# A change to a kernel

A Trainium2 kernel in raw Bass. Each change is traced through the code before it is run; then its result is given, and at the end why.

## The inputs

From the reference program:

~~~python
kernel_name = 'mk_conv_preact_d2_conv_nhwc768_r2_3e757d'
~~~

The reference program's inputs, by name, type and shape:

~~~text
x: float32 [4, 32, 32, 384]
L0_conv_in_proj_w: float32 [384, 384]
L0_conv_conv_w: float32 [192, 1, 3, 3]
L0_conv_conv_b: float32 [192]
L0_conv_x_proj_w: float32 [4, 56, 192]
L0_conv_dt_projs_w: float32 [4, 192, 24]
L0_conv_dt_projs_b: float32 [4, 192]
L0_conv_A_logs: float32 [768, 16]
L0_conv_Ds: float32 [768]
L0_conv_out_norm_g: float32 [192]
L0_conv_out_norm_b: float32 [192]
L0_conv_out_proj_w: float32 [384, 192]
L1_conv_router_w: float32 [4, 384]
L1_conv_router_b: float32 [4]
L1_conv_fc1_w: float32 [4, 96, 384]
L1_conv_fc1_b: float32 [4, 96]
L1_conv_fc2_w: float32 [4, 384, 96]
L1_conv_fc2_b: float32 [4, 384]
~~~

## The kernel

This version passes the check below. Parts that the changes do not touch are left out, as marked.

~~~python
from contextlib import ExitStack
import concourse.bass as bass
from concourse import mybir
F32 = mybir.dt.float32
BF16 = mybir.dt.bfloat16
ALU = mybir.AluOpType
ACT = mybir.ActivationFunctionType
AX_X = mybir.AxisListType.X
P = 128
BATCH = 4
HW = 32
L = HW * HW
C = 384
NC = C // P
DI = 192
HALF = DI - P
N = 16
R = 24
DIRS = 4
KIND = 3
PAIRS = BATCH // 2
TT = L // P
PAD = HW + 2
EXPERTS = 4
HID = 96
BANK = 512
PIECES = 3
PR = 32
UNIT = N
GROUP = 2 * UNIT
GROUPS = PAIRS * 2 * KIND
RING = 4
LAG = 3
LN2 = 0.693147
LOG_MAX = 80.0
def need(eng, semaphore, value):
    if isinstance(value, int) and value <= 0:
        return
    eng.wait_ge(semaphore, value)
def halves():
    return [slice(q * BANK, (q + 1) * BANK) for q in range(L // BANK)]
def head(nc, d):
    with ExitStack() as ctx:
        def sb(name, shape, dt=F32):
            return ctx.enter_context(nc.sbuf_tensor("h_" + name, shape, dt))
        def sem(name):
            return ctx.enter_context(nc.semaphore("h_" + name))
        eye = sb("eye", [P, P])
        win = sb("win", [P, NC, C])
        wx = sb("wx", [P, DIRS * KIND, P])
        gavg = sb("gavg", [P, NC * NC, P])
        conv_p = sb("conv_p", [P, KIND, 10])
        xin = sb("xin", [P, 2, TT, C])
        xt = sb("xt", [P, 2, NC, L])
# ... lines 55 to 73 left out
        big = [ctx.enter_context(nc.psum_tensor(f"h_big{i}", [P, L], F32)) for i in range(2)]
        pz = [ctx.enter_context(nc.psum_tensor(f"h_pz{i}", [P, BANK], F32)) for i in range(2)]
        pst = ctx.enter_context(nc.psum_tensor("h_pst", [P, BANK], F32))
# ... lines 77 to 102 left out
        def xd(pair, k):
            return pair * DIRS + k
        @block.sync
        def _(sp):
            for t, src in ((eye, d["eye"]), (win, d["win"]), (gavg, d["gavg"]), (wx, d["wx"]), (conv_p, d["conv_p"])):
                sp.dma_start(t[:], src).then_inc(weights_in, 16)
            for b in range(BATCH):
                if b >= 2:
                    sp.wait_ge(turned, NC * (b - 1))
                sp.dma_start(xin[:, b % 2], d["x"][b].rearrange("(t p) c -> p t c", p=P)).then_inc(x_in[b], 16)
            for pair in range(PAIRS):
                for b in (2 * pair, 2 * pair + 1):
                    sp.wait_ge(xt_ready, NC * (b + 1))
                    sp.dma_start(d["xt"][b].rearrange("c p l -> p c l"), xt[:, b % 2]).then_inc(xt_out[b], 16)
                sp.wait_ge(z_ready, TT * (pair + 1))
                sp.dma_start(d["sz"][pair], zt[:]).then_inc(z_out, 16)
                sp.wait_ge(xc_ready, KIND * (pair + 1))
                sp.dma_start(d["u"][pair, 0].rearrange("t p l -> p t l"), xc[:]).then_inc(u_out, 16)
                sp.wait_ge(xct_ready, KIND * (pair + 1))
                sp.dma_start(d["u"][pair, 1].rearrange("t p l -> p t l"), xct[:]).then_inc(u_out, 16)
                for k in range(DIRS):
                    i = xd(pair, k)
                    sp.wait_ge(lo_ready, i + 1)
                    for piece, t in enumerate((hi, mid, lo)):
                        for m in range(2):
                            sp.dma_start(d["bc"][pair, k, m, piece * PR:(piece + 1) * PR], t[m * PR:(m + 1) * PR, i % 2])\
                              .then_inc(bc_out[i % 2], 16)
                    sp.dma_start(d["dts"][pair, k], dts[2 * PR:P, i % 2]).then_inc(bc_out[i % 2], 16)
            for b in range(BATCH):
                sp.wait_ge(xt_out[b], 16)
            sp.wait_ge(z_out, 16 * PAIRS)
            sp.wait_ge(u_out, 32 * PAIRS)
            for i in range(2):
                sp.wait_ge(bc_out[i], 16 * 7 * PAIRS * DIRS // 2)
        @block.tensor
        def _(pe):
            pe.wait_ge(weights_in, 16 * 5)
            def transposes(pair):
                for b in (2 * pair, 2 * pair + 1):
                    pe.wait_ge(x_in[b], 16)
                    for c in range(NC):
                        i = b * NC + c
                        if b % 2 == 0 and c < 2:
                            if pair:
                                pe.wait_ge(xpad_ready, KIND * pair)
                        else:
                            pe.wait_ge(xt_ready, i - 1)
                        for t in range(TT):
                            mm = pe.transpose(big[i % 2][:, t * P:(t + 1) * P], xin[:, b % 2, t, c * P:(c + 1) * P], eye[:])
                        mm.then_inc(turned, 1)
            def group_stats(pair):
                for b in (2 * pair, 2 * pair + 1):
                    for step, src in ((0, mv), (1, chan_var)):
                        pe.wait_ge(stats, 2 * b + step + 1)
                        for co in range(NC):
                            for ci in range(NC):
                                rhs = mv[:, b, ci, 0:1] if step == 0 else chan_var[:, b, ci:ci + 1]
                                col = (b * 2 + step) * NC + co
                                mm = pe.matmul(pst[:, col:col + 1], gavg[:, ci * NC + co], rhs,
                                               start=(ci == 0), stop=(ci == NC - 1))
                        mm.then_inc(sums, 1)
            def in_proj(pair):
                pe.wait_ge(xn_ready, 2 * (pair + 1))
                pe.wait_ge(xt_ready, NC * 2 * (pair + 1))
                if pair:
                    pe.wait_ge(rest_ready, DIRS * pair)
                for kind in range(KIND):
                    i = pair * KIND + kind
# ... lines 171 to 214 left out
        def _(act):
            def copy_xt(pair):
                for b in (2 * pair, 2 * pair + 1):
                    for c in range(NC):
                        i = b * NC + c
                        act.wait_ge(turned, i + 1)
                        if b >= 2:
                            act.wait_ge(xt_out[b - 2], 16)
                            act.wait_ge(xn_ready, b - 1)
                        nc.scalar.copy(xt[:, b % 2, c], big[i % 2][:]).then_inc(xt_ready, 1)
            def root(pair):
                for b in (2 * pair, 2 * pair + 1):
                    act.wait_ge(sums, 2 * b + 2)
                    nc.scalar.activation(std[:, b], pst[:, (b * 2 + 1) * NC:(b * 2 + 2) * NC], ACT.Sqrt,
                                         bias=eps[:]).then_inc(std_ready, 1)
            def fill_xpad(pair):
                act.wait_ge(borders, 1)
                for kind in range(KIND):
                    act.wait_ge(xh_done, pair * KIND + kind + 1)
                    need(act, conv_step, pair * KIND * 9)
                    nc.scalar.copy(xpad[:, kind, 1:HW + 1, 1:HW + 1], big[kind % 2][:].rearrange("p (h w) -> p h w", h=HW))\
                      .then_inc(xpad_ready, 1)
            def silu_z(pair):
                for t in range(TT):
                    i = pair * TT + t
                    act.wait_ge(z_done, i + 1)
                    need(act, z_out, 16 * pair)
                    nc.scalar.activation(zt[:, t], pz[i % 2][:, 0:2 * DI], ACT.Silu).then_inc(z_ready, 1)
            def silu_conv(pair):
                for kind in range(KIND):
                    act.wait_ge(conv_step, (pair * KIND + kind + 1) * 9)
                    need(act, u_out, 32 * pair)
                    need(act, xct_ready, KIND * pair)
                    need(act, xd_done, DIRS * pair)
                    nc.scalar.activation(xc[:, kind], acc[:, kind], ACT.Silu, bias=conv_p[:, kind, 9:10]).then_inc(xc_ready, 1)
            def split(pair):
                for k in range(DIRS):
                    i = xd(pair, k)
                    src = big[k % 2]
                    act.wait_ge(xd_done, i + 1)
                    need(act, bc_out[i % 2], 16 * 7 * (i // 2))
                    nc.scalar.copy(dts[2 * PR:P, i % 2], src[2 * PR:P, :])
                    nc.scalar.copy(hi[:, i % 2], src[0:2 * PR, :]).then_inc(hi_ready, 1)
                    act.wait_ge(rest_ready, i + 1)
                    nc.scalar.copy(mid[:, i % 2], rest[:]).then_inc(mid_ready, 1)
            act.wait_ge(weights_in, 16 * 5)
            copy_xt(0)
            root(0)
            fill_xpad(0)
            silu_z(0)
            copy_xt(1)
            silu_conv(0)
            root(1)
            split(0)
            fill_xpad(1)
            silu_z(1)
            silu_conv(1)
            split(1)
        @block.vector
        def _(dve):
            chain = ctx.enter_context(nc.semaphore("h_chain"))
            links = [0]
            def link(ins):
                links[0] += 1
                ins.then_inc(chain, 1)
                dve.wait_ge(chain, links[0])
            link(nc.vector.memset(eps[:], 1e-5))
            def normalise(pair):
                for b in (2 * pair, 2 * pair + 1):
                    for c in range(NC):
                        dve.wait_ge(xt_ready, b * NC + c + 1)
                        for h, q in enumerate(halves()):
                            last = nc.vector.bn_stats(st[:, c, h], xt[:, b % 2, c, q])
                        link(last)
                        last = nc.vector.bn_aggr(mv[:, b, c], st[:, c].rearrange("p a s -> p (a s)"))
                    last.then_inc(stats, 1)
                    dve.wait_ge(stats, 2 * b + 1)
                    dve.wait_ge(sums, 2 * b + 1)
                    link(nc.vector.tensor_copy(gmean[:, b], pst[:, b * 2 * NC:(b * 2 + 1) * NC]))
                    link(nc.vector.tensor_tensor(dev[:, b], mv[:, b, :, 0], gmean[:, b], ALU.subtract))
                    link(nc.vector.tensor_tensor(dev[:, b], dev[:, b], dev[:, b], ALU.mult))
                    nc.vector.tensor_tensor(chan_var[:, b], mv[:, b, :, 1], dev[:, b], ALU.add).then_inc(stats, 1)
                    dve.wait_ge(std_ready, b + 1)
                    link(nc.vector.reciprocal(rstd[:, b], std[:, b]))
                    need(dve, z_done, TT * pair)
                    for c in range(NC):
                        last = nc.vector.tensor_scalar(xn[:, b % 2, c], xt[:, b % 2, c], gmean[:, b, c:c + 1],
                                                       rstd[:, b, c:c + 1], ALU.subtract, ALU.mult)
                    last.then_inc(xn_ready, 1)
            def convolve(pair):
                for kind in range(KIND):
                    dve.wait_ge(xpad_ready, pair * KIND + kind + 1)
                    need(dve, xc_ready, KIND * pair)
                    out = acc[:, kind].rearrange("p (h w) -> p h w", h=HW)
                    for tap in range(9):
                        view = xpad[:, kind, tap // 3:tap // 3 + HW, tap % 3:tap % 3 + HW]
                        w = conv_p[:, kind, tap:tap + 1]
                        at = (pair * KIND + kind) * 9 + tap
                        if tap == 0:
                            nc.vector.tensor_scalar(out, view, w, None, ALU.mult).then_inc(conv_step, 1)
                        else:
                            dve.wait_ge(conv_step, at)
                            nc.vector.scalar_tensor_tensor(out, view, w, out, ALU.mult, ALU.add).then_inc(conv_step, 1)
            def split(pair):
                for k in range(DIRS):
                    i = xd(pair, k)
                    dve.wait_ge(hi_ready, i + 1)
                    need(dve, lo_ready, i)
                    nc.vector.tensor_tensor(rest[:], big[k % 2][0:2 * PR, :], hi[:, i % 2], ALU.subtract).then_inc(rest_ready, 1)
                    dve.wait_ge(mid_ready, i + 1)
                    nc.vector.tensor_tensor(lo[:, i % 2], rest[:], mid[:, i % 2], ALU.subtract).then_inc(lo_ready, 1)
            dve.wait_ge(weights_in, 16 * 5)
            normalise(0)
            convolve(0)
            normalise(1)
            split(0)
            convolve(1)
            split(1)
        @block.gpsimd
        def _(pool):
            nc.gpsimd.memset(xpad[:], 0.0).then_inc(borders, 1)
            for pair in range(PAIRS):
                for kind in range(KIND):
                    pool.wait_ge(xc_ready, pair * KIND + kind + 1)
                    need(pool, u_out, 32 * pair)
                    need(pool, xd_done, DIRS * pair)
                    nc.gpsimd.tensor_copy(xct[:, kind].rearrange("p (w h) -> p h w", w=HW),
                                          xc[:, kind].rearrange("p (h w) -> p h w", h=HW)).then_inc(xct_ready, 1)
def scan(nc, d):
    with ExitStack() as ctx:
        def sb(name, shape, dt=F32):
            return ctx.enter_context(nc.sbuf_tensor("s_" + name, shape, dt))
        def sem(name):
            return ctx.enter_context(nc.semaphore("s_" + name))
        eye = sb("eye", [P, P])
        bc = sb("bc", [PIECES * PR, 2, 2, L], BF16)
        pick = sb("pick", [PIECES * PR, 2, N * P], BF16)
        dtr = sb("dtr", [2 * PR, 2, L])
        wdt = sb("wdt", [2 * PR, 2, P])
        par = sb("par", [P, 2, N + 3])
        u = sb("u", [P, 2, L])
        amin = sb("amin", [P, 2, N])
        aexp = sb("aexp", [P, 2, N])
        aneg = sb("aneg", [P, 2, N])
        dt_ = sb("dt", [P, 2, L])
        dtu = sb("dtu", [P, 2, L])
        ez = sb("ez", [P, L])
        rz = sb("rz", [P, L])
        lz = sb("lz", [P, L])
        qz = sb("qz", [P, L])
        a = sb("a", [P, RING, L])
        h = sb("h", [P, RING, L])
        hc = sb("hc", [P, RING, L])
        crow = sb("crow", [P, RING, L])
        dsum = sb("dsum", [P, 1])
        yout = sb("yout", [P, L])
        pb = ctx.enter_context(nc.psum_tensor("s_pb", [P, 2, L], F32))
        pc = ctx.enter_context(nc.psum_tensor("s_pc", [P, L], F32))
        py = ctx.enter_context(nc.psum_tensor("s_py", [P, L], F32))
        eye_in = sem("eye_in")
        loads = [sem(f"loads{i}") for i in range(2)]
        b_row = sem("b_row")
        c_row = sem("c_row")
        crow_ready = sem("crow_ready")
        a_ready = sem("a_ready")
        b_ready = sem("b_ready")
        h_ready = sem("h_ready")
        hc_ready = sem("hc_ready")
        y_added = sem("y_added")
        y_taken = sem("y_taken")
        y_stored = sem("y_stored")
        z_done = sem("z_done")
        z_taken = sem("z_taken")
        e_ready = sem("e_ready")
        l_ready = sem("l_ready")
        q_ready = sem("q_ready")
        s_ready = sem("s_ready")
        s2_ready = sem("s2_ready")
        s3_ready = sem("s3_ready")
        dt_ready = sem("dt_ready")
        dtu_ready = sem("dtu_ready")
        amin_ready = sem("amin_ready")
        aexp_ready = sem("aexp_ready")
        a_neg_ready = sem("a_neg_ready")
        dsum_ready = sem("dsum_ready")
        block = ctx.enter_context(nc.Block())
        def groups(eng, body):
            body(0, False)
            with eng.Fori(1, GROUPS - 1) as g:
                body(g, False)
            body(GROUPS - 1, True)
        def flow(s):
            return slice(None, None, -1) if s else slice(None)
        @block.sync
        def _(sp):
            sp.dma_start(eye[:], d["eye"]).then_inc(eye_in, 16)
            def load(s, pair, orient, kind):
                k = orient + 2 * s
                for dst, src in (
                    (bc[:, s, 0], d["bc_flat"][bass.ds((pair * DIRS + k) * 2, 1)]),
                    (bc[:, s, 1], d["bc_flat"][bass.ds((pair * DIRS + k) * 2 + 1, 1)]),
                    (pick[:, s], d["pick"][bass.ds(kind, 1)]),
                    (dtr[:, s], d["dts_flat"][bass.ds(pair * DIRS + k, 1)]),
                    (wdt[:, s], d["wdt"][bass.ds(k * KIND + kind, 1)]),
                    (par[:, s], d["par"][bass.ds(k * KIND + kind, 1)]),
                    (u[:, s], d["u_flat"][bass.ds((pair * 2 + orient) * KIND + kind, 1)]),
                ):
                    sp.dma_start(dst, src.rearrange("a p l -> p (a l)")).then_inc(loads[s], 16)
            for s in range(2):
                load(s, 0, 0, 0)
            with sp.Fori(1, GROUPS) as g:
                for s in range(2):
                    sp.wait_ge(h_ready, g * GROUP - GROUP + (s + 1) * UNIT)
                    sp.wait_ge(c_row, g * GROUP - GROUP + (s + 1) * UNIT)
                    if s == 1:
                        sp.wait_ge(y_taken, g)
                        sp.dma_start(d["y_flat"][bass.ds(g - 1, 1)].rearrange("a p l -> p (a l)"), yout[:]).then_inc(y_stored, 16)
                    po = g // KIND
                    load(s, po // 2, po % 2, g % KIND)
            sp.wait_ge(y_taken, GROUPS)
            sp.dma_start(d["y_flat"][bass.ds(GROUPS - 1, 1)].rearrange("a p l -> p (a l)"), yout[:]).then_inc(y_stored, 16)
            sp.wait_ge(y_stored, 16 * GROUPS)
        LOADED = 16 * 7
        @block.tensor
        def _(pe):
            def dt_product(g, s):
                pe.wait_ge(loads[s], (g + 1) * LOADED)
                for q in halves():
                    mm = pe.matmul(pc[:, q], wdt[:, s], dtr[:, s, q], start=True, stop=True)
                mm.then_inc(z_done, 1)
            def add_y(g, j):
                step = g * GROUP + j
                n = j % GROUP
                pe.wait_ge(hc_ready, step + 1)
                if n == 0:
                    need(pe, y_taken, g)
                for q in halves():
                    mm = pe.matmul(py[:, q], eye[:], hc[:, n % RING, q], start=(n == 0), stop=(n == GROUP - 1))
                mm.then_inc(y_added, 1)
            def body(g, last):
                for j in range(GROUP):
                    s, n = j // UNIT, j % UNIT
                    step = g * GROUP + j
                    if n == 0:
                        pe.wait_ge(loads[s], (g + 1) * LOADED)
                    need(pe, h_ready, step - 1)
                    for q in halves():
                        mm = pe.matmul(pb[:, j % 2, q], pick[:, s, n * P:(n + 1) * P], bc[:, s, 0, q], start=True, stop=True)
                    mm.then_inc(b_row, 1)
                    need(pe, crow_ready, step)
                    if n == 5 and not (last and s == 1):
                        pe.wait_ge(z_taken, g * 2 + s + 2)
                    for q in halves():
                        mm = pe.matmul(pc[:, q], pick[:, s, n * P:(n + 1) * P], bc[:, s, 1, q], start=True, stop=True)
                    mm.then_inc(c_row, 1)
                    if n == 4 and not (last and s == 1):
                        pe.wait_ge(crow_ready, step + 1)
                        dt_product(g + s, 1 - s)
                    if j >= LAG or not (isinstance(g, int) and g == 0):
                        add_y(g, j - LAG)
            pe.wait_ge(eye_in, 16)
            dt_product(0, 0)
            pe.wait_ge(z_taken, 1)
            groups(pe, body)
            for j in range(GROUP - LAG, GROUP):
                add_y(GROUPS - 1, j)
        @block.scalar
        def _(act):
            def take_z(g, s, unit):
                act.wait_ge(z_done, unit + 1)
                act.wait_ge(loads[s], (g + 1) * LOADED)
                need(act, dt_ready, unit)
                nc.scalar.activation(ez[:], pc[:], ACT.Abs, bias=par[:, s, N:N + 1]).then_inc(e_ready, 1)
                nc.scalar.activation(rz[:], pc[:], ACT.Relu, bias=par[:, s, N:N + 1]).then_inc(z_taken, 1)
            def exp_z(unit, s):
                act.wait_ge(e_ready, 2 * unit + 1)
                nc.scalar.activation(ez[:], ez[:], ACT.Exp, scale=-1.0).then_inc(e_ready, 1)
                act.wait_ge(amin_ready, unit + 1)
                nc.scalar.activation(aexp[:, s], amin[:, s], ACT.Exp).then_inc(aexp_ready, 1)
            def ln_z(unit):
                act.wait_ge(e_ready, 2 * unit + 2)
                nc.scalar.activation(lz[:], ez[:], ACT.Ln, bias=1.0).then_inc(l_ready, 1)
            def body(g, last):
                for j in range(GROUP):
                    s, n = j // UNIT, j % UNIT
                    step = g * GROUP + j
                    if n == 0:
                        act.wait_ge(dt_ready, g * 2 + s + 1)
                        act.wait_ge(a_neg_ready, g * 2 + s + 1)
                    need(act, h_ready, step - RING + 1)
                    nc.scalar.activation(a[:, j % RING], dt_[:, s], ACT.Exp, scale=aneg[:, s, n:n + 1]).then_inc(a_ready, 1)
                    need(act, hc_ready, step - RING + 1)
                    act.wait_ge(c_row, step + 1)
                    nc.scalar.copy(crow[:, j % RING], pc[:]).then_inc(crow_ready, 1)
                    if last and s == 1:
                        continue
                    if n == 4:
                        take_z(g + s, 1 - s, g * 2 + s + 1)
                    if n == 5 and not (last and s == 1):
                        exp_z(g * 2 + s + 1, 1 - s)
                    if n == 6:
                        ln_z(g * 2 + s + 1)
            act.preload_act_table_set("natural_log_exp_and_others")
            take_z(0, 0, 0)
            exp_z(0, 0)
            ln_z(0)
            groups(act, body)
        @block.vector
        def _(dve):
            def clamp_a(g, s, unit):
                dve.wait_ge(loads[s], (g + 1) * LOADED)
                nc.vector.tensor_scalar(amin[:, s], par[:, s, 0:N], LOG_MAX, None, ALU.min).then_inc(amin_ready, 1)
            def softplus_1(unit):
                dve.wait_ge(e_ready, 2 * unit + 2)
                nc.vector.tensor_scalar(qz[:], ez[:], 1.0, -1.0, ALU.add, ALU.add).then_inc(q_ready, 1)
            def softplus_2(unit, s):
                dve.wait_ge(q_ready, unit + 1)
                dve.wait_ge(l_ready, unit + 1)
                nc.vector.tensor_tensor(qz[:], lz[:], qz[:], ALU.subtract).then_inc(s_ready, 1)
                dve.wait_ge(aexp_ready, unit + 1)
                nc.vector.tensor_scalar(aneg[:, s], aexp[:, s], -1.0, None, ALU.mult).then_inc(a_neg_ready, 1)
            def softplus_3(unit, s):
                dve.wait_ge(s2_ready, unit + 1)
                nc.vector.scalar_tensor_tensor(lz[:], ez[:], LN2, qz[:], ALU.mult, ALU.max).then_inc(s3_ready, 1)
                dve.wait_ge(s3_ready, unit + 1)
                nc.vector.tensor_tensor(dt_[:, s], lz[:], rz[:], ALU.add).then_inc(dt_ready, 1)
            def take_y(g):
                dve.wait_ge(y_added, g * GROUP + GROUP)
                nc.vector.tensor_tensor(dsum[:], par[:, 1, N + 1:N + 2], par[:, 1, N + 2:N + 3], ALU.add).then_inc(dsum_ready, 1)
                dve.wait_ge(dsum_ready, g + 1)
                need(dve, y_stored, g * 16)
                nc.vector.scalar_tensor_tensor(yout[:], u[:, 1], dsum[:], py[:], ALU.mult, ALU.add).then_inc(y_taken, 1)
            def body(g, last):
                for j in range(GROUP):
                    s, n = j // UNIT, j % UNIT
                    step = g * GROUP + j
                    if n == 0:
                        dve.wait_ge(dtu_ready, g * 2 + s + 1)
                    dve.wait_ge(b_row, step + 1)
                    nc.vector.tensor_tensor(pb[:, j % 2], dtu[:, s], pb[:, j % 2], ALU.mult).then_inc(b_ready, 1)
                    dve.wait_ge(b_ready, step + 1)
                    dve.wait_ge(a_ready, step + 1)
                    need(dve, hc_ready, step - RING + 1)
                    f = flow(s)
                    nc.vector.tensor_tensor_scan(h[:, j % RING, f], a[:, j % RING, f], pb[:, j % 2, f], 0.0, ALU.mult, ALU.add)\
                      .then_inc(h_ready, 1)
                    if j == LAG and not (isinstance(g, int) and g == 0):
                        take_y(g - 1)
                    if last and s == 1:
                        continue
                    unit = g * 2 + s + 1
                    if n == 4:
                        clamp_a(g + s, 1 - s, unit)
                    if n == 6:
                        softplus_1(unit)
                    if n == 7:
                        softplus_2(unit, 1 - s)
                    if n == 9:
                        softplus_3(unit, 1 - s)
            clamp_a(0, 0, 0)
            softplus_1(0)
            softplus_2(0, 0)
            softplus_3(0, 0)
            groups(dve, body)
            take_y(GROUPS - 1)
        @block.gpsimd
        def _(pool):
            def add_e(unit):
                pool.wait_ge(s_ready, unit + 1)
                nc.gpsimd.tensor_tensor(qz[:], qz[:], ez[:], ALU.add).then_inc(s2_ready, 1)
            def times_u(unit, s):
                pool.wait_ge(dt_ready, unit + 1)
                nc.gpsimd.tensor_tensor(dtu[:, s], dt_[:, s], u[:, s], ALU.mult).then_inc(dtu_ready, 1)
            def body(g, last):
                for j in range(GROUP):
                    s, n = j // UNIT, j % UNIT
                    step = g * GROUP + j
                    pool.wait_ge(h_ready, step + 1)
                    pool.wait_ge(crow_ready, step + 1)
                    need(pool, y_added, step - RING + 1)
                    nc.gpsimd.tensor_tensor(hc[:, j % RING], h[:, j % RING], crow[:, j % RING], ALU.mult).then_inc(hc_ready, 1)
                    if last and s == 1:
                        continue
                    if n == 7:
                        add_e(g * 2 + s + 1)
                    if n == 9:
                        times_u(g * 2 + s + 1, 1 - s)
            add_e(0)
            times_u(0, 0)
            groups(pool, body)
def tail(nc, d):
    with ExitStack() as ctx:
        def sb(name, shape, dt=F32):
            return ctx.enter_context(nc.sbuf_tensor("t_" + name, shape, dt))
        def sem(name):
            return ctx.enter_context(nc.semaphore("t_" + name))
        eye = sb("eye", [P, P])
        gavg = sb("gavg", [P, NC * NC, P])
        wout = sb("wout", [P, 2, C])
        gam = sb("gam", [P, DI])
        bet = sb("bet", [P, DI])
        wr = sb("wr", [P, NC, EXPERTS])
        rb = sb("rb", [P, EXPERTS])
        w1 = sb("w1", [P, NC, C])
        b1 = sb("b1", [P, NC])
        w2 = sb("w2", [P, NC, C])
        b2 = sb("b2", [EXPERTS, C])
# ... lines 622 to 651 left out
        big = [ctx.enter_context(nc.psum_tensor(f"t_big{i}", [P, L], F32)) for i in range(3)]
        small = [ctx.enter_context(nc.psum_tensor(f"t_small{i}", [P, BANK], F32)) for i in range(2)]
        weights_in = sem("weights_in")
        NW = 12
# ... lines 656 to 687 left out
        def _(sp):
            sp.dma_start(eye[:], d["eye"]).then_inc(weights_in, 16)
            for pair in range(PAIRS):
                need(sp, sum_ready, KIND * pair)
                sp.dma_start(y0[:], d["y_flat"][(pair * 2) * KIND:(pair * 2 + 1) * KIND].rearrange("t p l -> p t l")).then_inc(y_in, 16)
                sp.dma_start(y1[:], d["y_flat"][(pair * 2 + 1) * KIND:(pair * 2 + 2) * KIND].rearrange("t p l -> p t l")).then_inc(y_in, 16)
                need(sp, yln, 4 * pair)
                sp.dma_start(sz[:].rearrange("p t b c -> p t (b c)"), d["sz"][pair]).then_inc(sz_in, 16)
                if pair == 0:
                    for t, src in ((gavg, d["gavg"]), (wout, d["wout"]), (wr, d["wr"]), (w1, d["w1"]), (b1, d["b1"]),
                                   (w2, d["w2"]), (b2, d["b2"]), (spread, d["spread"]),
                                   (gam, d["ln_g"].partition_broadcast(P)), (bet, d["ln_b"].partition_broadcast(P)),
                                   (rb, d["rb"].partition_broadcast(P))):
                        sp.dma_start(t[:], src).then_inc(weights_in, 16)
                for b in (2 * pair, 2 * pair + 1):
                    need(sp, x1_ready, NC * b)
                    sp.dma_start(xt[:], d["xt"][b].rearrange("c p l -> p c l")).then_inc(xt_in, 16)
                    for t in range(TT):
                        i = b * TT + t
                        sp.wait_ge(out_ready, i + 1)
                        sp.dma_start(d["out"][b, t * P:(t + 1) * P, :], out[:, i % 4]).then_inc(out_stored[i % 4], 16)
            for i in range(4):
                sp.wait_ge(out_stored[i], 16 * BATCH * TT // 4)
        @block.tensor
        def _(pe):
            pe.wait_ge(weights_in, 16 * NW)
            for pair in range(PAIRS):
                for t in range(TT):
# ... lines 716 to 720 left out
                    for kind in range(KIND):
                        mm = pe.transpose(small[i % 2][:, kind * P:(kind + 1) * P], yg[:, kind, t * P:(t + 1) * P], eye[:])
                    mm.then_inc(yt_done, 1)
                for kind in range(KIND):
# ... lines 725 to 730 left out
                for b in (2 * pair, 2 * pair + 1):
# ... lines 732 to 740 left out
                    for step in range(2):
                        pe.wait_ge(stats, 2 * b + step + 1)
                        if step == 0:
                            need(pe, out_ready, TT * b)
# ... lines 745 to 796 left out
        def _(act):
            act.wait_ge(weights_in, 16 * NW)
            for pair in range(PAIRS):
                for t in range(TT):
                    i = pair * TT + t
                    act.wait_ge(yt_done, i + 1)
                    need(act, back_done, KIND * pair)
                    src = small[i % 2]
                    nc.scalar.copy(yt[:, t, :, 0:P], src[:, 0:2 * P].rearrange("p (b c) -> p b c", b=2))
                    nc.scalar.copy(yt[:, t, :, P:DI], src[:, 2 * P:3 * P].rearrange("p (b c) -> p b c", b=2)).then_inc(yt_ready, 1)
                act.wait_ge(ln_stat, pair + 1)
                nc.scalar.activation(ln_r[:], ln_mv[:, :, :, 1], ACT.Sqrt, bias=eps[:]).then_inc(ln_std, 1)
                for kind in range(KIND):
                    act.wait_ge(back_done, pair * KIND + kind + 1)
                    nc.scalar.copy(yg[:, kind], big[kind][:]).then_inc(yg_ready, 1)
                for b in (2 * pair, 2 * pair + 1):
                    act.wait_ge(sums, 2 * b + 2)
                    nc.scalar.activation(std[:], small[0][:, NC:2 * NC], ACT.Sqrt, bias=eps[:]).then_inc(std_ready, 1)
                    act.wait_ge(lg_ready, b + 1)
                    nc.scalar.activation(pe_[:], pr[:], ACT.Exp).then_inc(ex_ready, 1)
                    for j in range(NC):
                        if j == 2:
                            act.wait_ge(f1_done, NC * b + 3)
                        else:
                            act.wait_ge(f1_done, NC * b + j + 1)
                        if j == 0:
                            need(act, f2_done, TT * b)
                        nc.scalar.activation(hid[:, j], big[j if j < 2 else 1][:], ACT.Gelu, bias=b1[:, j:j + 1]).then_inc(gelu_ready, 1)
                        if j == 1:
                            act.wait_ge(ct_done, b + 1)
                            nc.scalar.copy(combt[:], big[2][0:EXPERTS, :]).then_inc(ct_ready, 1)
                    for t in range(TT):
                        i = b * TT + t
                        act.wait_ge(f2_done, i + 1)
                        need(act, out_stored[i % 4], 16 * (i // 4))
                        nc.scalar.copy(out[:, i % 4], small[t % 2][:, 0:C]).then_inc(out_ready, 1)
        @block.vector
        def _(dve):
            chain = ctx.enter_context(nc.semaphore("t_chain"))
            links = [0]
            def link(ins):
                links[0] += 1
                ins.then_inc(chain, 1)
                dve.wait_ge(chain, links[0])
            V = nc.vector
            link(V.memset(eps[:], 1e-5))
            for pair in range(PAIRS):
                for kind in range(KIND):
                    dve.wait_ge(y_in, 32 * (pair + 1))
                    need(dve, op_done, 2 * NC * pair)
                    V.tensor_tensor(yg[:, kind].rearrange("p (h w) -> p h w", h=HW), y0[:, kind].rearrange("p (h w) -> p h w", h=HW),
                                    y1[:, kind].rearrange("p (w h) -> p h w", w=HW), ALU.add).then_inc(sum_ready, 1)
                if pair == 0:
                    dve.wait_ge(weights_in, 16 * NW)
                for t in range(TT):
# ... lines 852 to 855 left out
                    for b in range(2):
                        last = V.bn_aggr(ln_mv[:, t, b], ln_st[:, t, b])
                last.then_inc(ln_stat, 1)
                dve.wait_ge(ln_std, pair + 1)
                dve.wait_ge(ln_stat, pair + 1)
                link(V.reciprocal(ln_r[:], ln_r[:]))
                for t in range(TT):
                    for b in range(2):
                        last = V.tensor_scalar(yt[:, t, b], yt[:, t, b], ln_mv[:, t, b, 0:1], ln_r[:, t, b:b + 1], ALU.subtract, ALU.mult)
                last.then_inc(yln, 1)
                dve.wait_ge(yln, 4 * pair + 1)
                flat = yt[:].rearrange("p t b c -> p (t b) c")
                V.tensor_tensor(flat, flat, gam[:].unsqueeze(1).broadcast_to([P, 2 * TT, DI]), ALU.mult).then_inc(yln, 1)
                dve.wait_ge(yln, 4 * pair + 2)
                V.tensor_tensor(flat, flat, bet[:].unsqueeze(1).broadcast_to([P, 2 * TT, DI]), ALU.add).then_inc(yln, 1)
                dve.wait_ge(yln, 4 * pair + 3)
                dve.wait_ge(sz_in, 16 * (pair + 1))
                need(dve, back_done, KIND * pair)
                V.tensor_tensor(gated[:, :, 0:2], yt[:, :, :, 0:P], sz[:, :, :, 0:P], ALU.mult)
                V.tensor_tensor(gated[:, :, 2].rearrange("p t (b c) -> p t b c", b=2), yt[:, :, :, P:DI], sz[:, :, :, P:DI],
                                ALU.mult).then_inc(yln, 1)
                for b in (2 * pair, 2 * pair + 1):
                    dve.wait_ge(xt_in, 16 * (b + 1))
                    need(dve, f2_done, TT * b)
                    for c in range(NC):
                        dve.wait_ge(op_done, NC * b + c + 1)
                        V.tensor_tensor(x1[:, c], xt[:, c], big[c][:], ALU.add).then_inc(x1_ready, 1)
                        dve.wait_ge(x1_ready, NC * b + c + 1)
                        for h, q in enumerate(halves()):
                            last = V.bn_stats(st[:, c, h], x1[:, c, q])
                        link(last)
                        last = V.bn_aggr(mv[:, c], st[:, c].rearrange("p a s -> p (a s)"))
                    last.then_inc(stats, 1)
                    dve.wait_ge(stats, 2 * b + 1)
                    dve.wait_ge(sums, 2 * b + 1)
                    link(V.tensor_copy(gmean[:], small[0][:, 0:NC]))
                    link(V.tensor_tensor(dev[:], mv[:, :, 0], gmean[:], ALU.subtract))
                    link(V.tensor_tensor(dev[:], dev[:], dev[:], ALU.mult))
                    V.tensor_tensor(chan_var[:], mv[:, :, 1], dev[:], ALU.add).then_inc(stats, 1)
                    dve.wait_ge(std_ready, b + 1)
                    link(V.reciprocal(rstd[:], std[:]))
                    for c in range(NC):
                        last = V.tensor_scalar(xn[:, c], x1[:, c], gmean[:, c:c + 1], rstd[:, c:c + 1], ALU.subtract, ALU.mult)
                    last.then_inc(xn_ready, 1)
                    dve.wait_ge(lg_done, b + 1)
                    def wide(x, n=EXPERTS):
                        return x.unsqueeze(2).broadcast_to([P, TT, n])
# ... lines 903 to 921 left out
                    link(V.reciprocal(red[:], red[:]))
                    V.tensor_tensor(comb[:], pr[:], wide(red[:]), ALU.mult).then_inc(comb_ready, 1)
                    for j in range(NC):
                        dve.wait_ge(gelu_ready, NC * b + j + 1)
                        dve.wait_ge(sp_done, NC * b + j + 1)
                        V.tensor_tensor(hid[:, j], hid[:, j], (big[2] if j != 1 else big[0])[:], ALU.mult).then_inc(hw_ready, 1)
def bass_vision_mamba_moe(nc, x, eye, win, wx, gavg, conv_p, pick, wdt, par, wout, ln_g, ln_b, wr, rb, w1, b1, w2, b2, spread, out):
    def scratch(name, shape, dt=F32):
        return nc.dram_tensor("scratch_" + name, shape, dt, kind="Internal").ap()
    bc = scratch("bc", (PAIRS, DIRS, 2, PIECES * PR, L), BF16)
# ... lines 932 to 935 left out
        par=par, wout=wout, ln_g=ln_g, ln_b=ln_b, wr=wr, rb=rb, w1=w1, b1=b1, w2=w2, b2=b2, spread=spread,
        out=out.rearrange("b h w c -> b (h w) c"),
        xt=scratch("xt", (BATCH, NC, P, L)), sz=scratch("sz", (PAIRS, P, TT, 2 * DI)),
        bc=bc, dts=dts, u=u, y_flat=scratch("y", (GROUPS, P, L)),
        bc_flat=bc.rearrange("a k m r l -> (a k m) r l"), dts_flat=dts.rearrange("a k r l -> (a k) r l"),
        u_flat=u.rearrange("a o t p l -> (a o t) p l"),
# ... lines 942 to 952 left out
    def by_kind(w):
        w = np.moveaxis(w, -1, 0)
        return np.stack([w[0:P], w[0:P], np.concatenate([w[P:], w[P:]])])
    wx = np.zeros((DIRS, KIND, P, P), f)
    xw = a["L0_conv_x_proj_w"]
    for kind in range(KIND):
# ... lines 959 to 973 left out
    pick = np.zeros((KIND, PIECES, 2, N, N, P), f)
    for kind in range(KIND):
# ... lines 976 to 980 left out
    wdt = np.zeros((DIRS, KIND, 2 * PR, P), f)
# ... lines 982 to 987 left out
    par = np.zeros((DIRS, KIND, P, N + 3), f)
# ... lines 989 to 1008 left out
_INS = ["x", "eye", "win", "wx", "gavg", "conv_p", "pick", "wdt", "par", "wout", "ln_g", "ln_b", "wr", "rb", "w1", "b1", "w2",
        "b2", "spread"]
def kernel(**inputs):
# ... lines 1012 to 1020 left out
    for name in _INS:
        a = _np.ascontiguousarray(laid[name])
        arrays[f"in_{name}_dram"] = a
        args.append(nc.dram_tensor(f"in_{name}_dram", a.shape, _mybir.dt.from_np(a.dtype), kind="ExternalInput").ap())
    args.append(nc.dram_tensor("out_0_dram", (BATCH, HW, HW, C), F32, kind="ExternalOutput").ap())
# ... lines 1026 to 1029 left out
~~~

## The check

Each version is built for the chip and then run in the instruction-level simulator with its race detector on. The run must end, and the outputs must be finite and agree with the reference within bounds. A version can fail by a data race, a semaphore race, a deadlock, NaN or inf, wrong values, a read of memory that it has not written, or a refusal by the build. The simulator fills memory that was never written with NaN and refuses most reads of bytes that still belong to an earlier tile.

## Change 1, to the kernel above

~~~diff
--- before.py
+++ after.py
@@ -30,7 +30,10 @@
 GROUP = 2 * UNIT
 GROUPS = PAIRS * 2 * KIND
 RING = 4
-LAG = 3
+HC_RING = 8
+LAG = 4
+AHEAD = 2
+PREP = 6
 LN2 = 0.693147
 LOG_MAX = 80.0
 def need(eng, semaphore, value):
@@ -364,7 +367,8 @@
         qz = sb("qz", [P, L])
         a = sb("a", [P, RING, L])
         h = sb("h", [P, RING, L])
-        hc = sb("hc", [P, RING, L])
+        hc = sb("hc", [P, HC_RING, L])
+        du = sb("du", [P, L])
         crow = sb("crow", [P, RING, L])
         dsum = sb("dsum", [P, 1])
         yout = sb("yout", [P, L])
@@ -397,6 +401,7 @@
         aexp_ready = sem("aexp_ready")
         a_neg_ready = sem("a_neg_ready")
         dsum_ready = sem("dsum_ready")
+        skip_ready = sem("skip_ready")
         block = ctx.enter_context(nc.Block())
         def groups(eng, body):
             body(0, False)
@@ -408,29 +413,36 @@
         @block.sync
         def _(sp):
             sp.dma_start(eye[:], d["eye"]).then_inc(eye_in, 16)
-            def load(s, pair, orient, kind):
-                k = orient + 2 * s
+            def load(s, rows):
+                bc_row, kind, dts_row, par_row, u_row = rows
                 for dst, src in (
-                    (bc[:, s, 0], d["bc_flat"][bass.ds((pair * DIRS + k) * 2, 1)]),
-                    (bc[:, s, 1], d["bc_flat"][bass.ds((pair * DIRS + k) * 2 + 1, 1)]),
+                    (bc[:, s, 0], d["bc_flat"][bass.ds(bc_row, 1)]),
+                    (bc[:, s, 1], d["bc_flat"][bass.ds(bc_row + 1, 1)]),
                     (pick[:, s], d["pick"][bass.ds(kind, 1)]),
-                    (dtr[:, s], d["dts_flat"][bass.ds(pair * DIRS + k, 1)]),
-                    (wdt[:, s], d["wdt"][bass.ds(k * KIND + kind, 1)]),
-                    (par[:, s], d["par"][bass.ds(k * KIND + kind, 1)]),
-                    (u[:, s], d["u_flat"][bass.ds((pair * 2 + orient) * KIND + kind, 1)]),
+                    (dtr[:, s], d["dts_flat"][bass.ds(dts_row, 1)]),
+                    (wdt[:, s], d["wdt"][bass.ds(par_row, 1)]),
+                    (par[:, s], d["par"][bass.ds(par_row, 1)]),
+                    (u[:, s], d["u_flat"][bass.ds(u_row, 1)]),
                 ):
                     sp.dma_start(dst, src.rearrange("a p l -> p (a l)")).then_inc(loads[s], 16)
+            def rows_of(g, s):
+                po, kind = g // KIND, g % KIND
+                pair, k = po // 2, po % 2 + 2 * s
+                return (pair * DIRS + k) * 2, kind, pair * DIRS + k, k * KIND + kind, g
             for s in range(2):
-                load(s, 0, 0, 0)
+                load(s, rows_of(0, s))
             with sp.Fori(1, GROUPS) as g:
+                rows = [[sp.snap(v) for v in rows_of(g, s)] for s in range(2)]
+                last_y = sp.snap(g - 1)
+                steps = [sp.snap(g * GROUP - GROUP + (s + 1) * UNIT) for s in range(2)]
                 for s in range(2):
-                    sp.wait_ge(h_ready, g * GROUP - GROUP + (s + 1) * UNIT)
-                    sp.wait_ge(c_row, g * GROUP - GROUP + (s + 1) * UNIT)
+                    sp.wait_ge(h_ready, steps[s])
+                    sp.wait_ge(c_row, steps[s])
                     if s == 1:
-                        sp.wait_ge(y_taken, g)
-                        sp.dma_start(d["y_flat"][bass.ds(g - 1, 1)].rearrange("a p l -> p (a l)"), yout[:]).then_inc(y_stored, 16)
-                    po = g // KIND
-                    load(s, po // 2, po % 2, g % KIND)
+                        sp.wait_ge(skip_ready, g)
+                    load(s, rows[s])
+                sp.wait_ge(y_taken, g)
+                sp.dma_start(d["y_flat"][bass.ds(last_y, 1)].rearrange("a p l -> p (a l)"), yout[:]).then_inc(y_stored, 16)
             sp.wait_ge(y_taken, GROUPS)
             sp.dma_start(d["y_flat"][bass.ds(GROUPS - 1, 1)].rearrange("a p l -> p (a l)"), yout[:]).then_inc(y_stored, 16)
             sp.wait_ge(y_stored, 16 * GROUPS)
@@ -449,32 +461,45 @@
                 if n == 0:
                     need(pe, y_taken, g)
                 for q in halves():
-                    mm = pe.matmul(py[:, q], eye[:], hc[:, n % RING, q], start=(n == 0), stop=(n == GROUP - 1))
+                    mm = pe.matmul(py[:, q], eye[:], hc[:, n % HC_RING, q], start=(n == 0), stop=(n == GROUP - 1))
                 mm.then_inc(y_added, 1)
+            def spread_c(g, j, last=False):
+                step = g * GROUP + j
+                s, n = j // UNIT % 2, j % UNIT
+                if n == 0:
+                    pe.wait_ge(loads[s], (g + 1 + j // GROUP) * LOADED)
+                need(pe, crow_ready, step)
+                if n == PREP + AHEAD + 1 and not (last and s == 1):
+                    pe.wait_ge(z_taken, g * 2 + j // UNIT + 2)
+                for q in halves():
+                    mm = pe.matmul(pc[:, q], pick[:, s, n * P:(n + 1) * P], bc[:, s, 1, q], start=True, stop=True)
+                mm.then_inc(c_row, 1)
             def body(g, last):
+                first = isinstance(g, int) and g == 0
                 for j in range(GROUP):
                     s, n = j // UNIT, j % UNIT
                     step = g * GROUP + j
-                    if n == 0:
-                        pe.wait_ge(loads[s], (g + 1) * LOADED)
                     need(pe, h_ready, step - 1)
                     for q in halves():
                         mm = pe.matmul(pb[:, j % 2, q], pick[:, s, n * P:(n + 1) * P], bc[:, s, 0, q], start=True, stop=True)
                     mm.then_inc(b_row, 1)
-                    need(pe, crow_ready, step)
-                    if n == 5 and not (last and s == 1):
-                        pe.wait_ge(z_taken, g * 2 + s + 2)
-                    for q in halves():
-                        mm = pe.matmul(pc[:, q], pick[:, s, n * P:(n + 1) * P], bc[:, s, 1, q], start=True, stop=True)
-                    mm.then_inc(c_row, 1)
-                    if n == 4 and not (last and s == 1):
-                        pe.wait_ge(crow_ready, step + 1)
+                    if j >= LAG:
+                        add_y(g, j - LAG)
+                    elif not first:
+                        if j < LAG - 1:
+                            add_y(g, j - LAG)
+                        if j == LAG - 2:
+                            add_y(g, -1)
+                    if not (last and j + AHEAD >= GROUP):
+                        spread_c(g, j + AHEAD, last)
+                    if n == PREP and not (last and s == 1):
+                        pe.wait_ge(crow_ready, step + AHEAD + 1)
                         dt_product(g + s, 1 - s)
-                    if j >= LAG or not (isinstance(g, int) and g == 0):
-                        add_y(g, j - LAG)
             pe.wait_ge(eye_in, 16)
             dt_product(0, 0)
             pe.wait_ge(z_taken, 1)
+            for j in range(AHEAD):
+                spread_c(0, j)
             groups(pe, body)
             for j in range(GROUP - LAG, GROUP):
                 add_y(GROUPS - 1, j)
@@ -503,20 +528,26 @@
                         act.wait_ge(a_neg_ready, g * 2 + s + 1)
                     need(act, h_ready, step - RING + 1)
                     nc.scalar.activation(a[:, j % RING], dt_[:, s], ACT.Exp, scale=aneg[:, s, n:n + 1]).then_inc(a_ready, 1)
-                    need(act, hc_ready, step - RING + 1)
-                    act.wait_ge(c_row, step + 1)
-                    nc.scalar.copy(crow[:, j % RING], pc[:]).then_inc(crow_ready, 1)
+                    if not (last and j + AHEAD >= GROUP):
+                        take_c(g, j + AHEAD)
                     if last and s == 1:
                         continue
-                    if n == 4:
+                    if n == PREP:
                         take_z(g + s, 1 - s, g * 2 + s + 1)
                     if n == 5 and not (last and s == 1):
                         exp_z(g * 2 + s + 1, 1 - s)
-                    if n == 6:
+                    if n == PREP + 2:
                         ln_z(g * 2 + s + 1)
+            def take_c(g, j):
+                step = g * GROUP + j
+                need(act, hc_ready, step - RING + 1)
+                act.wait_ge(c_row, step + 1)
+                nc.scalar.copy(crow[:, j % RING], pc[:]).then_inc(crow_ready, 1)
             act.preload_act_table_set("natural_log_exp_and_others")
             take_z(0, 0, 0)
             exp_z(0, 0)
+            for j in range(AHEAD):
+                take_c(0, j)
             ln_z(0)
             groups(act, body)
         @block.vector
@@ -540,16 +571,24 @@
                 nc.vector.tensor_tensor(dt_[:, s], lz[:], rz[:], ALU.add).then_inc(dt_ready, 1)
             def take_y(g):
                 dve.wait_ge(y_added, g * GROUP + GROUP)
+                dve.wait_ge(skip_ready, g + 1)
+                need(dve, y_stored, g * 16)
+                nc.vector.tensor_tensor(yout[:], du[:], py[:], ALU.add).then_inc(y_taken, 1)
+            def skip_part(g):
                 nc.vector.tensor_tensor(dsum[:], par[:, 1, N + 1:N + 2], par[:, 1, N + 2:N + 3], ALU.add).then_inc(dsum_ready, 1)
                 dve.wait_ge(dsum_ready, g + 1)
-                need(dve, y_stored, g * 16)
-                nc.vector.scalar_tensor_tensor(yout[:], u[:, 1], dsum[:], py[:], ALU.mult, ALU.add).then_inc(y_taken, 1)
+                need(dve, y_taken, g)
+                nc.vector.tensor_scalar(du[:], u[:, 1], dsum[:], None, ALU.mult).then_inc(skip_ready, 1)
             def body(g, last):
                 for j in range(GROUP):
                     s, n = j // UNIT, j % UNIT
                     step = g * GROUP + j
                     if n == 0:
                         dve.wait_ge(dtu_ready, g * 2 + s + 1)
+                    if j == LAG and not (isinstance(g, int) and g == 0):
+                        take_y(g - 1)
+                    if j == GROUP - 1:
+                        skip_part(g)
                     dve.wait_ge(b_row, step + 1)
                     nc.vector.tensor_tensor(pb[:, j % 2], dtu[:, s], pb[:, j % 2], ALU.mult).then_inc(b_ready, 1)
                     dve.wait_ge(b_ready, step + 1)
@@ -558,18 +597,16 @@
                     f = flow(s)
                     nc.vector.tensor_tensor_scan(h[:, j % RING, f], a[:, j % RING, f], pb[:, j % 2, f], 0.0, ALU.mult, ALU.add)\
                       .then_inc(h_ready, 1)
-                    if j == LAG and not (isinstance(g, int) and g == 0):
-                        take_y(g - 1)
                     if last and s == 1:
                         continue
                     unit = g * 2 + s + 1
-                    if n == 4:
+                    if n == PREP:
                         clamp_a(g + s, 1 - s, unit)
-                    if n == 6:
+                    if n == PREP + 2:
                         softplus_1(unit)
-                    if n == 7:
+                    if n == PREP + 3:
                         softplus_2(unit, 1 - s)
-                    if n == 9:
+                    if n == PREP + 5:
                         softplus_3(unit, 1 - s)
             clamp_a(0, 0, 0)
             softplus_1(0)
@@ -591,13 +628,13 @@
                     step = g * GROUP + j
                     pool.wait_ge(h_ready, step + 1)
                     pool.wait_ge(crow_ready, step + 1)
-                    need(pool, y_added, step - RING + 1)
-                    nc.gpsimd.tensor_tensor(hc[:, j % RING], h[:, j % RING], crow[:, j % RING], ALU.mult).then_inc(hc_ready, 1)
+                    need(pool, y_added, step - HC_RING + 1)
+                    nc.gpsimd.tensor_tensor(hc[:, j % HC_RING], h[:, j % RING], crow[:, j % RING], ALU.mult).then_inc(hc_ready, 1)
                     if last and s == 1:
                         continue
-                    if n == 7:
+                    if n == PREP + 3:
                         add_e(g * 2 + s + 1)
-                    if n == 9:
+                    if n == PREP + 5:
                         times_u(g * 2 + s + 1, 1 - s)
             add_e(0)
             times_u(0, 0)
~~~

### Trace

1. The diff in order.
   - Constants: `LAG` 3 to 4; new `HC_RING = 8`, `AHEAD = 2`, `PREP = 6`.
   - `scan` SBUF: `hc` gets 8 slots, new `du`; new semaphore `skip_ready`.
   - Sync: `load` takes row numbers from `rows_of`, snapped per trip; the s=1 load waits on `skip_ready`, and the y store comes after both loads.
   - Tensor: `spread_c` writes `pc` two steps ahead; `add_y` uses `HC_RING` and moves; `dt_product` goes to n == PREP.
   - Scalar: `take_c` copies `pc` to `crow` two steps ahead; `take_z` goes to n == PREP and `ln_z` to PREP + 2; the `exp_z` line is context.
   - Vector: `skip_part` writes `du`; `take_y` adds `du` and `py`, and moves before the scan; prep stages move to 6, 8, 9, 11.
   - Gpsimd: `hc` slot and wait; stages move to 9 and 11.

2. Space. Bytes per partition: eye 512, bc 8192, pick 8192, dtr 8192, wdt 1024, par 152, u 8192, amin/aexp/aneg 384, dt and dtu 16384, ez/rz/lz/qz 16384, a/h/crow 49152, hc 32768, du and yout 8192, dsum 4. The sum is 157724, far below the 208 KiB or so that the Trainium skill gives as usable. PSUM is unchanged: pb 4 banks, pc 2, py 2, which is 8 of 8.

3. Sync rows. For g=4, s=1: po=1, kind=1, pair=0, k=3; bc row 6, dts row 3, par row 10, u row 4. The old u row was (0*2+1)*3+1 = 4, the same. For g=11: po=3, pair=1, u row (2+1)*3+2 = 11, so `g` is the right replacement. The values are snapped inside the loop, per trip, so they are not stale. Rows agree at both ends.

4. Does the s=1 load overwrite `par[:, 1]` or `u[:, 1]` while the skip term reads them? `skip_part(g)` reads both and its last op increments `skip_ready`; trip g waits for `skip_ready` g, which is group g-1 finished. `dsum` has its own `dsum_ready` wait before use. `du` is rewritten only after `need(dve, y_taken, g)`, when `take_y(g-1)` has finished reading. `yout` is rewritten after `y_stored` g*16. These are ordered.

5. Operands of the new instructions. `tensor_tensor(yout, du, py)` on Vector has one PSUM input, which the Trainium skill's PSUM page allows (two would be the problem). The gpsimd product touches only SBUF. `du` is written by `skip_part` at j=31 of each group, before `take_y` waits on `skip_ready`. Legal.

6. Prologue by hand. Tensor runs `dt_product(0, 0)` (z_done 1) and waits for z_taken 1. Scalar's `take_z(0, 0, 0)` writes Abs with e_ready 1, then Relu with z_taken 1. `exp_z(0, 0)` waits for e_ready >= 1, writes `ez` and brings e_ready to 2; its amin_ready 1 comes from `clamp_a(0, 0, 0)`. `spread_c(0, 0)` gives c_row 1, `take_c(0, 0)` gives crow_ready 1, `spread_c(0, 1)` needs crow_ready 1 and gives c_row 2, and `take_c(0, 1)` gives crow_ready 2. `ln_z(0)` finds e_ready 2. The prologue completes with e_ready at 2. `take_c` is defined before its first call, although after `body`.

7. First trips of group 0. At j=0 Tensor writes pb half 0, then `spread_c(0, 2)` needs crow_ready 2 and gives c_row 3. Scalar at j=0 writes a slot 0 and takes c 2. At j=2 `take_c(0, 4)` reuses crow slot 0 after hc_ready 1. Could that circle? hc 1 needs h_ready 1 and crow_ready 1, both available. At j=4 `take_c(0, 6)` needs hc_ready 3, and hc 3 needs only scan step 2 and crow_ready 3. At j=5 `take_c(0, 7)` needs hc_ready 4 and c_row 8; Tensor's `spread_c(0, 7)` at j=5 needs crow_ready 7, which j=4 gave. No cycle is here.

8. Slots in these trips. pb half j%2 is rewritten after `h_ready` step-1, so its earlier scan is finished. h slot reuse waits for hc_ready step-3, a slot reuse for h_ready step-3. hc slots 0 to 4 are fresh, and `add_y(0, 0)` at Tensor's j=4 waits for hc_ready 1. `pc` alternates between Tensor and Scalar through c_row and crow_ready. py is read only by `take_y`, later. No unordered access appears before j=5.

9. Scalar's prep stages inside `body`. The lines after the diff are `if n == PREP: take_z(...)`, with PREP 6; `if n == 5 and not (last and s == 1): exp_z(...)`; and `if n == PREP + 2: ln_z(...)`. Before the change the order was take_z at 4, exp_z at 5, ln_z at 6. Does exp_z at 5 now come before its take_z at 6? For g=0, s=0, n=5 the unit is 1, and `exp_z(1, 1)` begins with `act.wait_ge(e_ready, 3)`.

10. Who can bring e_ready from 2 to 3? It is incremented in two places, the Abs in `take_z` and the Exp in `exp_z`, both on Scalar. The prologue spent units 1 and 2. The third increment is the Abs of `take_z(0, 1, 1)`, issued at n=6, after the blocked wait in the same in-order stream. Scalar therefore stops for ever at group 0, j=5, having given a_ready 6 and crow_ready 8.

11. Spread of the stop. Vector's scan at step 6 waits for a_ready 7, which never comes; h_ready stays at 6. Gpsimd waits at step 6 for h_ready 7. Tensor gets to j=7 with b_row 7 given: `need(pe, h_ready, 6)` passes there, but at j=6 `spread_c(0, 8)` is satisfied by crow_ready 8 and then `dt_product` waits for crow_ready 9. That corrects the first clause: Tensor halts at j=6, before j=7. Sync waits for h_ready 16. No engine can release Scalar.

12. Remaining places, briefly. At group boundaries, `add_y` for steps -4, -3, -2 and -1 is issued at j=0, 1 and 2 (two of them at 2), and `take_y(g-1)` at j=4 precedes `add_y(g, 0)`, which waits for y_taken g. Tensor at j=4 has already issued b_row for step 4 and Vector calls `take_y` before waiting for it, so this closes. `spread_c` at n=9 waits for z_taken before reusing pc, and `dt_product` waits for crow_ready step+3 first, which matches the lead of two. Of this only the wait for `crow_ready` step+3 is reached, and Tensor halts there.

13. Weighing. The self-wait of step 10 does not depend on timing, since both the wait and its only remaining increments sit on one engine in the wrong order. Nothing earlier in `scan` races or is refused by the printed lines, and `head` is untouched. The forecast is a hang in the sixth step of the first group, with Scalar waiting for `e_ready` 3.

Verdict before the run: it deadlocks (chance of passing: 2 in 100).

### Result

The version deadlocked.

~~~text
DeadlockException: Deadlock detected!
simulate(): machine quiescent with 8 timeline(s) still parked — deadlock:
  Core 0: ACT waits for an instruction of its own.
  The program has branches, so an instruction said to be still to come may never run.
  Core 0: ACT is stuck at I-2245 (Activation, kernel.py:516): s_e_ready (Sem148) is 2 and must be >= 3. ACT I-2245 (Activation, kernel.py:516) would add 1, but ACT is stuck at it; 9 more instructions would add to it.
  Core 0: SP is stuck at I-1094 (EventSemaphore, just before kernel.py:427): s_h_ready (Sem141) is 6 and must be >= 16. DVE I-2917 (TensorScalarPtr, kernel.py:598) would add 1, but comes 1 instruction after I-2916, where DVE is stuck; 89 more instructions would add to it.
  Core 0: DVE is stuck at I-2916 (EventSemaphore, just before kernel.py:598): s_a_ready (Sem139) is 6 and must be >= 7. ACT I-2249 (Activation, kernel.py:530) would add 1, but comes 2 instructions after I-2245, where ACT is stuck; 89 more instructions would add to it.
  Core 0: PE is stuck at I-1268 (EventSemaphore, just before kernel.py:455): s_crow_ready (Sem138) is 8 and must be >= 9. ACT I-2252 (TensorCopy, kernel.py:545) would add 1, but comes 4 instructions after I-2245, where ACT is stuck; 87 more instructions would add to it.
  Core 0: PL is stuck at I-3681 (EventSemaphore, just before kernel.py:632): s_h_ready (Sem141) is 6 and must be >= 7. DVE I-2917 (TensorScalarPtr, kernel.py:598) would add 1, but comes 1 instruction after I
~~~

## Trying a fix

Steps 9 to 11 found it: ACT, stuck at I-2245 with `s_e_ready` 2 and needing 3, is `exp_z` at `n == 5` ahead of `take_z` at `PREP`. The repair must place it at `PREP + 1`, between `take_z` and `ln_z`. The message is cut in the PL line.

~~~diff
--- before.py
+++ after.py
@@ -535,5 +535,5 @@
                     if n == PREP:
                         take_z(g + s, 1 - s, g * 2 + s + 1)
-                    if n == 5 and not (last and s == 1):
+                    if n == PREP + 1 and not (last and s == 1):
                         exp_z(g * 2 + s + 1, 1 - s)
                     if n == PREP + 2:
~~~

At n=6 the Abs gives `e_ready` 3, so `exp_z` at n=7 passes and gives 4, which `ln_z` and `softplus_1` at n=8 need. `clamp_a` at n=6 supplies `amin_ready`, and no wait of Vector before it needs the Exp. No count or space changes. The risk is a fault in the parts never reached, such as the group boundaries or the new loads; their waits close on a reading. Chance of passing: 91 in 100.

The patched version passed the check.

The run confirms that `exp_z` at `PREP + 1` ends the hang; the patched version was not run on a chip. The patch cures the fault: the Abs of `take_z` is now issued before the `exp_z` wait that counts it. It gives up nothing of the change, adds no wait, and leaves no other stage at its old number. The word "must" in the try is too strict: by a reading of the lines, `exp_z` after `take_z` at `n == PREP`, or before `ln_z` at `n == PREP + 2`, would end the hang too. What is needed is the order `take_z`, `exp_z`, `ln_z` on Scalar.

## Why change 1 failed

The rule that decides the case is that a wait cannot be met only by increments that come later in its own queue. It follows from the code and the message. Before the change the literals 4 and 5 kept `take_z` ahead of `exp_z`. The Trainium skill's TensorE page calls the ScalarE queue strict FIFO, and its page on debugging hangs lists unsatisfiable semaphore waits as a hang cause, so a chip would hang too (not run).

The trace in hindsight. The forecast was right and reached the real cause. Steps 9 and 10 decided it, and the message confirms the stop values of steps 10 and 11. One clause is false, in step 11: "Tensor gets to j=7 with b_row 7 given". PE halts in j=6, before `dt_product`, as the same step then corrects. The boundary readings of step 12 and the `skip_part` ordering of step 4 lie beyond the stop in this run; the patched version keeps those lines, and its run settles them for the simulator.

To carry over. When a staged pipeline's literal step numbers are replaced by a named constant, list every stage on each engine, those left at a literal too. Check that each wait still comes after the increments of its own queue that it needs, above all where only that queue increments the semaphore.
